# A change to a kernel

A Trainium2 kernel in raw Bass. Each change is traced through the code before it is run; then its result is given, and at the end why.

## The inputs

From the reference program:

~~~python
kernel_name = 'mk_gps_d1_gnn_r8_2c2934'
~~~

The reference program's inputs, by name, type and shape:

~~~text
x: float32 [1250, 1024]
src: int32 [40000]
dst: int32 [40000]
edge_type_8: int32 [40000]
L0_gnn_weight: float32 [8, 1024, 1024]
L0_gnn_root: float32 [1024, 1024]
L0_gnn_bias: float32 [1024]
L0_gnn_w_gate: float32 [2048, 1024]
L0_gnn_b_gate: float32 [1024]
L0_mix_Wq: float32 [1024, 1024]
L0_mix_Wk: float32 [1024, 1024]
L0_mix_Wv: float32 [1024, 1024]
L0_mix_Wg: float32 [1024, 1024]
L0_mix_bg: float32 [1024]
L0_mix_Wo: float32 [1024, 1024]
L0_ffn_W_f: float32 [1024, 2048]
L0_ffn_b_f: float32 [1024]
L0_ffn_W_i: float32 [1024, 2048]
L0_ffn_b_i: float32 [1024]
L0_ffn_W_o: float32 [1024, 2048]
L0_ffn_b_o: float32 [1024]
L0_ffn_W_c: float32 [1024, 2048]
L0_ffn_b_c: float32 [1024]
~~~

## The kernel

This version passes the check below. Parts that the changes do not touch are left out, as marked.

~~~python
from contextlib import ExitStack
import concourse.bass as bass
from concourse import mybir
F32 = mybir.dt.float32
F32R = mybir.dt.float32r
BF16 = mybir.dt.bfloat16
I16 = mybir.dt.int16
I32 = mybir.dt.int32
ALU = mybir.AluOpType
ACT = mybir.ActivationFunctionType
AX = mybir.AxisListType
N = 1250
D = 1024
E = 40000
R = 8
T = 10
P = N // T
K = D // 128
H = 512
HEAD = 64
PAIRS = D // (2 * HEAD)
EC = E // P
B = R * T
CAP = 5
SLOTS = CAP * 128
MAX_ROUNDS = -(-E // SLOTS)
SORTED = E + (MAX_ROUNDS + 1) * SLOTS
KEY = 128
NO_ROW = 4096
LN_EPS = 1e-5
CB = 8
COUNTS = EC // CB
V_, G_, ROOT_, GATEX_, K_, Q_, O_ = range(7)
STAGES_A = 7
STORED = 4
INPUT_, CELL_, OUTPUT_ = range(3)
STAGES_E = 3
CONSTS = 3
TILE_IN = 32
KV_COPIES = 4
def is_first(i):
    return isinstance(i, int) and i == 0
def up(size):
    return (size + 31) // 32 * 32
OFFSETS_AT = (ROOT_, 2)
PLACES = 12
def sorted_beside(s, t):
    if t == T - 1:
        return 0, 0
    if s == V_ and t >= 1:
        return 3 * t - 3, 3 * t
    if s == G_:
        return 24 + 5 * t, 29 + 5 * t
    if s == ROOT_ and t < 2:
        return 69 + 6 * t, min(75 + 6 * t, B)
    return 0, 0
def counted_beside(s, t):
    if t == T - 1:
        return 0, 0
    if s == GATEX_ and t >= 1:
        return 3 * t - 3, 3 * t
    if s == K_:
        return min(24 + 2 * t, COUNTS), min(26 + 2 * t, COUNTS)
    return 0, 0
class Tally:
    def __init__(self, sem):
        self.sem, self.n = sem, 0
    def inc(self, instruction):
        self.n += 1
        instruction.then_inc(self.sem, 1)
    def wait(self, engine):
        engine.wait_ge(self.sem, self.n)
def build(nc, x, src, dst, edge_type, weight, root, bias, w_gate, b_gate, Wq, Wk, Wv, Wg, bg, Wo,
          W_i, b_i, W_o, b_o, W_c, b_c, out):
    with ExitStack() as ctx:
        def sem(name):
            return ctx.enter_context(nc.semaphore(name))
        def dram(name, shape, dt=F32):
            return nc.dram_tensor(name, shape, dt).ap()
# ... lines 80 to 89 left out
        def rows(t):
            return slice(t * P, (t + 1) * P)
        top = [up(nc.sbuf_base)]
        def at(offset, name, shape, dt=F32):
            return nc.alloc_sbuf_tensor_at(name, shape, dt, offset=offset)
        def put(name, shape, dt=F32):
            size = {F32: 4, F32R: 4, I32: 4, BF16: 2}[dt]
            for n in shape[1:]:
                size *= n
            a = at(top[0], name, shape, dt)
            top[0] += up(size)
            return a
        ident = put("ident", [128, 128])
        iota = put("iota", [128, P])
        meta = put("meta", [128, B + 8], I32)
        inv = put("inv", [128, B])
        ksum = put("ksum", [128, PAIRS, 2])
        stats = put("stats", [128, 16])
        den = put("den", [128, 16])
        ones2 = put("ones2", [128, 2])
        idx = put("idx", [128, 2, 8], I32)
        bias_at = top[0]
        bias_sb = put("bias_sb", [128, D])
        pay_at = top[0]
        pay = put("pay", [128, EC, 2], I32)
        pos = put("pos", [128, EC], I32)
        Whi = put("Whi", [128, K, D], F32R)
        Wlo = put("Wlo", [128, K, D], F32R)
        Wraw = put("Wraw", [128, K, D])
        free = top[0]
        aThi = put("aThi", [128, T, K, P], F32R)
        aTlo = put("aTlo", [128, T, K, P], F32R)
        io_at = top[0]
        io = put("io", [128, 2, D])
        res = put("res", [128, 2, D])
        small_at = top[0]
        kv = at(small_at, "kv", [128, PAIRS, 128])
        qT = at(small_at + 4096, "qT", [128, K, P])
        raw_edges = at(free + (T - 1) * K * P * 4, "raw_edges", [128, 3, EC], I32)
        top[0] = small_at
        bucket = put("bucket", [128, EC])
        node = put("node", [128, EC])
# ... lines 132 to 147 left out
        OH = put("OH", [128, 2, CAP, P], F32R)
        Ghi = put("Ghi", [128, 2, D], F32R)
        Glo = put("Glo", [128, 2, D], F32R)
        U = put("U", [128, T, D])
# ... lines 152 to 164 left out
        x1s = at(small_at, "x1s", [128, 2, D])
        ones = at(io_at, "ones", [128, P])
        before = at(io_at + 512, "before", [128, P])
        place = at(io_at + 1024, "place", [128, 2, EC])
        nobody = at(io_at + 1024 + 8 * EC, "nobody", [128, 2 * (SORTED - E) // 128], I32)
        acc = ctx.enter_context(nc.psum_tensor("acc", [128, 2, 2, H], F32))
        tp = ctx.enter_context(nc.psum_tensor("tp", [128, 2, H], F32))
        aux = ctx.enter_context(nc.psum_tensor("aux", [128, 2, H], F32))
        tpv = tp[:, :, 0:4 * P]
        turned_weight = (aux, tp)
        degrees = aux[0:P, 1, 256:256 + B]
        def as_blocks(a):
            return a.rearrange("p (h b) n -> p h (b n)", h=2)
        w_raw = [sem(f"w_raw{k}") for k in range(K)]
        w_hi, w_lo = sem("w_hi"), sem("w_lo")
        kstep = sem("kstep")
        x_in = [sem(f"x_in{i}") for i in range(2)]
        ln_done, xn_st = sem("ln_done"), [sem(f"xn_st{i}") for i in range(2)]
        turned, at_hi, at_lo = sem("turned"), sem("at_hi"), sem("at_lo")
        bias_in = sem("bias_in")
        evac = sem("evac")
        sig = sem("sig")
        res_st = [sem(f"res_st{i}") for i in range(2)]
        acc_st = [sem(f"acc_st{i}") for i in range(2)]
        neg, expd = sem("neg"), sem("expd")
        kv_done, kv_sb = sem("kv_done"), sem("kv_sb")
        q_turned, q_T, num_done, num_out, o_turned, ot_hi, ot_lo = (
            sem(n) for n in ("q_turned", "q_T", "num_done", "num_out", "o_turned", "ot_hi", "ot_lo"))
        const, edges_in, sent = sem("const"), sem("edges_in"), sem("sent")
        edges_made = sem("edges_made")
        dve_step, pool_step = sem("dve_step"), sem("pool_step")
        passed_dve, passed_pool = sem("passed_dve"), sem("passed_pool")
        sort_cum, sort_sum, sort_off, pos_done, scattered = (
            sem(n) for n in ("sort_cum", "sort_sum", "sort_off", "pos_done", "scattered"))
        cnt_oh, cnt_mm, inv_done, meta_done = (
            sem(n) for n in ("cnt_oh", "cnt_mm", "inv_done", "meta_done"))
        pay_in, tables = sem("pay_in"), sem("tables")
        u_in = sem("u_in")
        idx_ready, oh_ready = sem("idx_ready"), sem("oh_ready")
        raw_in = [sem(f"raw_in{c}") for c in range(CAP)]
        g_zero, g_hi, g_lo, agg = sem("g_zero"), sem("g_hi"), sem("g_lo"), sem("agg")
        mean_out, m_turned, mt_hi, mt_lo, acc_free = (
            sem(n) for n in ("mean_out", "m_turned", "mt_hi", "mt_lo", "acc_free"))
        kv_zero, sort_const, keybase_done, table_step = (
# ... lines 209 to 223 left out
        A_TILES = STAGES_A * T
# ... lines 225 to 227 left out
        def io_count(s, t):
            return TILE_IN * ({V_: 0, K_: 1, Q_: 2, O_: 3}[s] * (T // 2) + t // 2 + 1)
        LO_CREDIT, AGG_CREDIT, ACC_CREDIT = CAP, 2, 2
        block = ctx.enter_context(nc.Block())
        def move_tile(engine, to, source, signal):
            for part in (slice(0, P // 16 * 16), slice(P // 16 * 16, P)):
                engine.dma_start(to[part, :], source[part, :]).then_inc(signal, 16)
        @block.sync
        def _(sp):
            def load_w(stage, source):
                for k in range(K):
                    if stage:
                        sp.wait_ge(w_lo, K * (stage - 1) + k + 1)
                    sp.dma_start(Wraw[:, k, :], source[k * 128:(k + 1) * 128, :]).then_inc(w_raw[k], 16)
            def load_io(t, source):
                move_tile(sp, io[0:P, t % 2, :], source[rows(t), :], x_in[t % 2])
            def load_bias(source):
                sp.dma_start(bias_sb[0:P, :], source.rearrange("(o n) -> o n", o=1)
                             .to_broadcast([P, D])).then_inc(bias_in, 16)
            def store_tile(s, t):
                if s == G_:
                    sp.wait_ge(sig, t + 1)
                else:
                    sp.wait_ge(evac, s * T + t + 1)
                move_tile(sp, scratch_a[s][rows(t), :], res[0:P, t % 2, :], res_st[t % 2])
            load_io(0, x)
# ... lines 254 to 257 left out
            for s in range(STAGES_A):
                if s in biases_a:
                    if s > G_:
                        sp.wait_ge(evac, s * T)
                    load_bias(biases_a[s])
                if s > V_:
                    load_w(s + 1, weights_a[s + 1] if s + 1 < STAGES_A else weight[0])
                if s == Q_:
                    for t in range(2):
                        sp.wait_ge(kv_done, T - 1 + t)
                        load_io(t, g_d)
                if s == O_:
# ... lines 270 to 272 left out
                for t in range(T):
# ... lines 274 to 293 left out
                    if s == K_ and t >= 1 and t + 1 < T:
                        sp.wait_ge(kv_done, t)
                        load_io(t + 1, v_d)
                    if s == Q_ and t >= 1 and t + 1 < T:
                        sp.wait_ge(num_out, t)
                        load_io(t + 1, g_d)
                    if s == O_ and t >= 1 and t + 1 < T:
                        sp.wait_ge(evac, s * T + t)
                        load_io(t + 1, x)
                if s == STORED - 1:
                    for i in range(2):
                        sp.wait_ge(res_st[i], TILE_IN * STORED * (T // 2))
                        sp.wait_ge(xn_st[i], TILE_IN * (T // 2))
            def load_sums(first, last):
                for t in range(first, last):
                    move_tile(sp, U[0:P, t, :], ur_d[rows(t), :], u_in)
            sp.wait_ge(kstep, (A_TILES - 1) * K)
            load_sums(0, 3)
            sp.wait_ge(evac, A_TILES)
            sp.wait_ge(kstep, A_TILES * K)
            sp.wait_ge(acc_st[0], TILE_IN * (T // 2))
# ... lines 315 to 319 left out
            def load_relation(r, w0):
                for k in range(K):
                    sp.wait_ge(w_lo, w0 + k)
                    sp.dma_start(Wraw[:, k, :], all_w[bass.ds(r * D + k * 128, 128), :]).then_inc(w_raw[k], 16)
# ... lines 324 to 330 left out
            def load_gate_tile(t):
                for i, a in enumerate((zx_d, xn_d, acc_d)):
                    move_tile(sp, ld[t % 2][0:P, i, :], a[rows(t), :], ld_in[t % 2])
            def load_lstm_w(s, source):
                for m in range(K):
                    if s == 1:
                        sp.wait_ge(w2_lo, m + 1)
                    elif m == 0:
                        sp.wait_ge(w2_turned, K * (s - 1))
                    sp.dma_start(Wraw[:, m, :], source[m * 128:(m + 1) * 128, D:2 * D]).then_inc(w2_raw[m], 16)
# ... lines 341 to 343 left out
            def load_e(t, source):
                move_tile(sp, io[0:P, t % 2, :], source[rows(t), :], e_in[t % 2])
# ... lines 346 to 399 left out
        def _(pe):
            def split_product(slot, lhs_hi, lhs_lo, k, signal=kstep):
                first, last = k == 0, k == K - 1
                for a, w, start, stop in ((lhs_hi, Whi, first, False), (lhs_hi, Wlo, False, False),
                                          (lhs_lo, Whi, False, last)):
                    for h in range(2):
                        mm = nc.tensor.matmul(acc[0:P, slot, h, :], a, w[:, k, h * H:(h + 1) * H],
                                              start=start, stop=stop)
                mm.then_inc(signal, 1)
            def turn(source):
                for k in range(K):
                    tr = nc.tensor.transpose(tp[:, k // 4, (k % 4) * P:(k % 4 + 1) * P],
                                             source[:, k * 128:(k + 1) * 128], ident[0:P, 0:P])
                return tr
            def turn_x(t):
                pe.wait_ge(ln_done, t + 1)
                if t:
                    pe.wait_ge(at_lo, t)
                turn(io[0:P, t % 2, :]).then_inc(turned, 1)
            def kv_tile(t):
                pe.wait_ge(evac, K_ * T + t + 1)
                pe.wait_ge(x_in[t % 2], io_count(K_, t))
                for h in range(PAIRS):
                    cols = slice(h * 128, (h + 1) * 128)
                    nc.tensor.matmul(tp[:, h // 4, (h % 4) * 128:(h % 4 + 1) * 128], res[0:P, t % 2, cols],
                                     io[0:P, t % 2, cols], start=(t == 0 and h % 4 == 0), stop=(t == T - 1),
                                     skip_group_check=True)
                    mm = nc.tensor.matmul(aux[:, 0, 2 * h:2 * h + 2], res[0:P, t % 2, cols], ones2[0:P, :],
                                          start=(t == 0 and h == 0), stop=(t == T - 1), skip_group_check=True)
                mm.then_inc(kv_done, 1)
            def turn_q(t):
                pe.wait_ge(evac, Q_ * T + t + 1)
                if t == 0:
                    pe.wait_ge(kv_sb, KV_COPIES)
                else:
                    pe.wait_ge(ot_lo, t)
                turn(res[0:P, t % 2, :]).then_inc(q_turned, 1)
            def numerator(t):
                pe.wait_ge(q_T, t + 1)
                if t:
                    pe.wait_ge(num_out, t)
                for h in range(PAIRS):
                    nc.tensor.matmul(acc[0:P, t % 2, h // 4, (h % 4) * 128:(h % 4 + 1) * 128], qT[:, h, :],
                                     kv[:, h, :], start=True, stop=True)
                    mm = nc.tensor.matmul(aux[0:P, 1, 2 * h:2 * h + 2], qT[:, h, :], ksum[:, h, :],
                                          start=True, stop=True)
                mm.then_inc(num_done, 1)
            def turn_o(t):
                pe.wait_ge(num_out, t + 1)
                pe.wait_ge(q_T, t + 1)
                turn(res[0:P, t % 2, :]).then_inc(o_turned, 1)
            def sort_sums():
                pe.wait_ge(sort_cum, 1)
                pe.wait_ge(sort_const, 3)
                nc.tensor.matmul(aux[0:P, 1, 0:B], ones[0:P, :], per[0:P, :], start=True, stop=True)
                nc.tensor.matmul(aux[0:P, 1, 128:128 + B], before[0:P, :], per[0:P, :],
                                 start=True, stop=True).then_inc(sort_sum, 1)
            def count_step(n):
                pe.wait_ge(cnt_oh, 2 * (n + 1))
                for j in range(CB):
                    mm = nc.tensor.matmul(degrees, oh_node[0:P, j, :], oh_bucket[0:P, j, :],
                                          start=(n == 0 and j == 0), stop=(n == COUNTS - 1 and j == CB - 1))
                mm.then_inc(cnt_mm, 1)
            def sums(i, slot, blocks):
                for c in blocks:
# ... lines 465 to 472 left out
                    for part, start, stop in ((Ghi, c == 0, False), (Glo, False, c == CAP - 1)):
                        for h in range(2):
                            mm = nc.tensor.matmul(aux[0:P, h, :], OH[:, slot, c, :],
                                                  part[:, g, h * H:(h + 1) * H], start=start, stop=stop)
                    mm.then_inc(agg, 1)
            def turn_mean(i):
                pe.wait_ge(mean_out, i + 1)
                if not is_first(i):
                    pe.wait_ge(mt_lo, i)
                turn(mean[0:P, :]).then_inc(m_turned, 1)
            def beside_product(i, slot, k):
                if k % 2 == 0:
                    if k < 6:
                        sums(i, slot, range(k, min(k + 2, CAP)))
                    else:
                        turn_mean(i)
# ... lines 489 to 509 left out
            def tile_a(s, t):
# ... lines 511 to 515 left out
                elif q >= 2:
                    pe.wait_ge(evac, q - 1)
                if s == V_:
                    pe.wait_ge(at_lo, t + 1)
# ... lines 520 to 536 left out
            def bucket_step(i, slot, weight_count, last=False):
                for k in range(K):
                    if not last:
                        beside_product(i + 1, 1 - slot, k)
                    if k == 0:
                        pe.wait_ge(mt_lo, i + 1)
                        pe.wait_ge(acc_free, i + 1)
                    pe.wait_ge(w_lo, weight_count + k)
                    split_product(slot, mThi[:, slot, k, :], mTlo[:, slot, k, :], k)
            pe.wait_ge(evac, A_TILES)
            with pe.Fori(0, rounds) as rnd:
                i0 = rnd * B
# ... lines 549 to 563 left out
            def turn_u(t):
                if t == 0:
                    pe.wait_ge(b_out, 1)
                else:
                    pe.wait_ge(ut_lo, t)
                turn(U[0:P, t, :]).then_inc(u_turned, 1)
            def turn_weight(s, k):
                if k == 0:
                    for m in range(K):
                        pe.wait_ge(w2_raw[m], 16 * (s + 1))
                if k == 1:
                    pe.wait_ge(et_lo, 1 if s == 1 else T)
                if (s - 1) * K + k >= 2:
                    pe.wait_ge(w2_lo, K * s + k - 1)
                for m in range(K):
                    tr = nc.tensor.transpose(turned_weight[k % 2][:, m // 4, (m % 4) * 128:(m % 4 + 1) * 128],
                                             Wraw[:, m, k * 128:(k + 1) * 128], ident[:, :])
                tr.then_inc(w2_turned, 1)
            def turn_x1(t):
                pe.wait_ge(ln2_done, t + 1)
                if t == 0:
                    pe.wait_ge(ut_lo, T)
                else:
                    pe.wait_ge(et_lo, t)
                if t == 1:
                    pe.wait_ge(w2_lo, 2 * K)
                turn(io[0:P, t % 2, :]).then_inc(x1_turned, 1)
            turn_u(0)
            for t in range(T):
# ... lines 593 to 623 left out
        def _(act):
            def split_w(stage, k, raw_count, free_count, raw=w_raw, free=kstep, done=w_hi):
                act.wait_ge(raw[k], raw_count)
                if free_count is not None:
                    act.wait_ge(free, free_count)
                nc.scalar.copy(Whi[:, k, :], Wraw[:, k, :]).then_inc(done, 1)
            def split_w_a(s, blocks=range(K)):
                for k in blocks:
                    split_w(s, k, 16 * (s + 1), s * T * K - K + k + 1 if s else None)
            def at_tile(t):
                act.wait_ge(turned, t + 1)
                nc.scalar.copy(as_blocks(aThi[:, t, :, :]), tpv).then_inc(at_hi, 1)
            def turned_q(t):
                act.wait_ge(q_turned, t + 1)
                if t:
                    act.wait_ge(num_done, t)
                else:
                    act.wait_ge(kv_sb, KV_COPIES)
                nc.scalar.copy(as_blocks(qT[:, :, :]), tpv).then_inc(q_T, 1)
            def turned_o(t):
                act.wait_ge(o_turned, t + 1)
                nc.scalar.copy(as_blocks(aThi[:, t, :, :]), tpv).then_inc(ot_hi, 1)
            def hi_part(i, slot, c):
                act.wait_ge(raw_in[c], (i + 1) * 16)
                act.wait_ge(agg, i * CAP + (c + 1))
                nc.scalar.copy(Ghi[:, (slot * CAP + c) % 2, :], Graw[:, c, :]).then_inc(g_hi, 1)
            def means(i, b):
                act.wait_ge(agg, i * CAP + (CAP + AGG_CREDIT))
                if not is_first(i):
                    act.wait_ge(m_turned, i)
                nc.scalar.activation(mean[0:P, :], aux[0:P, :, :].rearrange("p h n -> p (h n)"), ACT.Copy,
                                     scale=inv[0:P, bass.ds(b, 1)]).then_inc(mean_out, 1)
            def turned_means(i, slot):
                act.wait_ge(m_turned, i + 1)
                act.wait_ge(kstep, A_TILES * K if is_first(i) else i * K + (A_TILES - 1) * K)
                nc.scalar.copy(as_blocks(mThi[:, slot, :, :]), tpv).then_inc(mt_hi, 1)
            def split_relation(stage, blocks):
                for k in blocks:
                    split_w(stage, k, (stage + 1) * 16, stage * (T * K) + (k + 1 - K))
            def round_start(i, stage):
                split_relation(stage, range(K))
                for c in range(CAP):
                    hi_part(i, 0, c)
                hi_part(i + 1, 1, 0)
                means(i, 0)
                hi_part(i + 1, 1, 1)
                turned_means(i, 0)
# ... lines 671 to 690 left out
            def relation_work(i, b, stage, first=False, last=False):
                bucket_work(i, 0, b, None if first else (stage, range(4, K)))
                bucket_work(i + 1, 1, b + 1)
                with act.Fori(1, T // 2 - 1) as tt:
                    bucket_work(i + tt * 2, 0, b + tt * 2)
                    bucket_work(i + tt * 2 + 1, 1, b + tt * 2 + 1)
                bucket_work(i + (T - 2), 0, b + (T - 2), left=1 if last else 2)
                if not last:
                    bucket_work(i + (T - 1), 1, b + (T - 1), early=(stage + 1, range(0, 2)), late=(stage + 1, range(2, 4)))
# ... lines 700 to 702 left out
            for s in range(STAGES_A):
                for t in range(T):
# ... lines 705 to 730 left out
                    if s == V_:
# ... lines 732 to 734 left out
                        nc.scalar.copy(res[0:P, t % 2, :], acc[0:P, t % 2, :, :].rearrange("p h n -> p (h n)")
                                       ).then_inc(evac, 1)
                    if s == G_:
                        act.wait_ge(evac, s * T + t + 1)
                        nc.scalar.activation(res[0:P, t % 2, :], res[0:P, t % 2, :], ACT.Sigmoid).then_inc(sig, 1)
                    if s in (K_, Q_):
                        act.wait_ge(neg, (s - K_) * T + t + 1)
                        nc.scalar.activation(res[0:P, t % 2, :], res[0:P, t % 2, :], ACT.Exp).then_inc(expd, 1)
                    if s == O_:
                        act.wait_ge(evac, s * T + t + 1)
                        move_tile(act, acc_d[rows(t), :], res[0:P, t % 2, :], acc_st[t % 2])
            act.wait_ge(meta_done, 2)
# ... lines 747 to 756 left out
            def u_tile(t):
                act.wait_ge(u_turned, t + 1)
                if t >= 2:
                    act.wait_ge(kstep2, K * (t - 1))
                nc.scalar.copy(as_blocks(uThi[:, t % 2, :, :]), tpv).then_inc(ut_hi, 1)
                if t >= 2:
                    act.wait_ge(x1_made, t - 1)
                nc.scalar.activation(th[0:P, t % 2, :], U[0:P, t, :], ACT.Tanh).then_inc(th_done, 1)
            def split_w_e(s):
                for k in range(K):
                    act.wait_ge(w2_turned, K * (s - 1) + k + 1)
                    act.wait_ge(kstep2, s * T * K - K + k + 1)
                    nc.scalar.copy(Whi[:, k, :], turned_weight[k % 2][:, :, :].rearrange("p h n -> p (h n)")
                                   ).then_inc(w2_hi, 1)
# ... lines 771 to 778 left out
            def x1_tile(t):
                act.wait_ge(x1_turned, t + 1)
                if t == 1:
                    for i in range(2):
                        act.wait_ge(x1_st[i], TILE_IN * (T // 2))
                nc.scalar.copy(as_blocks(aThi[:, t, :, :]), tpv).then_inc(et_hi, 1)
            x1_tile(0)
            split_w_e(1)
            for s in range(STAGES_E):
                for t in range(T):
# ... lines 789 to 793 left out
                    f = ACT.Tanh if s == CELL_ else ACT.Sigmoid
                    nc.scalar.activation(res[0:P, t % 2, :], res[0:P, t % 2, :], f).then_inc(e_act, 1)
                    if s == CELL_:
                        act.wait_ge(cell, t + 1)
                        nc.scalar.activation(res[0:P, t % 2, :], res[0:P, t % 2, :], ACT.Tanh).then_inc(cell_th, 1)
        @block.vector
        def _(dve):
            step = Tally(dve_step)
            def chain(instruction):
                step.inc(instruction)
                step.wait(dve)
            def split_w(k, count, hi=w_hi, done=w_lo):
                dve.wait_ge(hi, count)
                nc.vector.tensor_tensor(Wlo[:, k, :], Wraw[:, k, :], Whi[:, k, :].bitcast(F32),
                                        ALU.subtract).then_inc(done, 1)
            def inverse_sqrt(v, y, work):
                chain(nc.vector.tensor_scalar(v, v, LN_EPS, None, ALU.add))
                chain(nc.vector.tensor_scalar(y.bitcast(I32), v.bitcast(I32), 1, None, ALU.logical_shift_right))
                chain(nc.vector.tensor_scalar(y.bitcast(I32), y.bitcast(I32), -1.0, float(0x5F3759DF),
                                              ALU.mult, ALU.add))
                for _ in range(3):
                    chain(nc.vector.scalar_tensor_tensor(work, y, v, y, ALU.mult, ALU.mult))
                    chain(nc.vector.tensor_scalar(work, work, -0.5, 1.5, ALU.mult, ALU.add))
                    chain(nc.vector.tensor_tensor(y, y, work, ALU.mult))
            def layer_norm(a):
                for h in range(2):
                    step.inc(nc.vector.bn_stats(stats[0:P, 6 * h:6 * h + 6], a[:, h * H:(h + 1) * H]))
                step.wait(dve)
                chain(nc.vector.bn_aggr(stats[0:P, 12:14], stats[0:P, 0:12]))
                inverse_sqrt(stats[0:P, 13:14], stats[0:P, 14:15], stats[0:P, 0:1])
                return nc.vector.tensor_scalar(a, a, stats[0:P, 12:13], stats[0:P, 14:15],
                                               ALU.subtract, ALU.mult)
            def ln_x(t):
                dve.wait_ge(x_in[t % 2], io_count(V_, t))
                layer_norm(io[0:P, t % 2, :]).then_inc(ln_done, 1)
            def lo_of_turned(out_hi, out_lo, hi, count, done):
                dve.wait_ge(hi, count)
                nc.vector.tensor_tensor(as_blocks(out_lo), tpv, as_blocks(out_hi).bitcast(F32),
                                        ALU.subtract).then_inc(done, 1)
            def sort_bucket(b):
                chain(nc.vector.tensor_scalar(onehot_b[0:P, :], bucket[0:P, :], float(b), None, ALU.is_equal))
                chain(nc.vector.tensor_tensor_scan(scan[0:P, b % 2, :], onehot_b[0:P, :], onehot_b[0:P, :],
                                                   cum[0:P, b:b + 1], ALU.add, ALU.bypass))
                step.inc(nc.vector.copy_predicated(sel[0:P, :], onehot_b[0:P, :].bitcast(I16), scan[0:P, b % 2, :]))
                chain(nc.vector.tensor_copy(cum[0:P, b + 1:b + 2], scan[0:P, b % 2, EC - 1:EC]))
            def sort_offsets():
# ... lines 840 to 849 left out
                nc.vector.tensor_scalar(meta[0:P, B:B + 1], stats[0:P, 15:16], -0.4995, None,
                                        ALU.add).then_inc(meta_done, 1)
            def place_buckets(first, count):
                def offsets(b):
                    return nc.vector.tensor_scalar(place[0:P, b % 2, :], bucket[0:P, :], float(b),
                                                   off[0:P, b:b + 1], ALU.is_equal, ALU.mult)
                chain(offsets(first))
                for b in range(first, first + count):
                    if b + 1 < first + count:
                        step.inc(offsets(b + 1))
                    chain(nc.vector.tensor_tensor(sel[0:P, :], sel[0:P, :], place[0:P, b % 2, :], ALU.add))
                if first + count == B:
                    nc.vector.tensor_copy(pos[0:P, :], sel[0:P, :]).then_inc(pos_done, 1)
            def count_step(n):
                if n:
                    dve.wait_ge(cnt_mm, n)
                for out_oh, value, width in ((oh_node, node, P), (oh_bucket, bucket, B)):
                    nc.vector.tensor_tensor(
                        out_oh[0:P, :, :], value[0:P, n * CB:(n + 1) * CB].unsqueeze(2).to_broadcast([P, CB, width]),
                        iota[0:P, 0:width].unsqueeze(1).to_broadcast([P, CB, width]), ALU.is_equal).then_inc(cnt_oh, 1)
            def in_degrees():
                dve.wait_ge(cnt_mm, COUNTS)
                nc.vector.tensor_scalar(inv[0:P, :], degrees, 1.0, None, ALU.max).then_inc(inv_done, 1)
                dve.wait_ge(inv_done, 1)
                nc.vector.reciprocal(inv[0:P, :], inv[0:P, :]).then_inc(inv_done, 1)
            def product(slot):
                return acc[0:P, slot, :, :].rearrange("p h n -> p (h n)")
            def elu_plus_one(s, t):
                n = (s - K_) * T + t
                dve.wait_ge(kstep, K * (s * T + t + 1))
                nc.vector.tensor_scalar(res[0:P, t % 2, :], product(t % 2), 0.0, None, ALU.min).then_inc(neg, 1)
                dve.wait_ge(expd, n + 1)
                nc.vector.scalar_tensor_tensor(res[0:P, t % 2, :], product(t % 2), 0.0, res[0:P, t % 2, :],
                                               ALU.max, ALU.add).then_inc(evac, 1)
            def kv_to_sbuf():
                dve.wait_ge(kv_done, T)
                both = tp[:, :, :].rearrange("p h (b n) -> p (h b) n", n=128)
                for h in range(2):
                    part, cols = slice(h * HEAD, (h + 1) * HEAD), slice(h * HEAD, (h + 1) * HEAD)
                    nc.vector.tensor_copy(kv[part, :, cols], both[part, :, cols]).then_inc(kv_sb, 1)
                    nc.vector.tensor_copy(ksum[part, :, h], aux[part, 0, h:2 * PAIRS:2]).then_inc(kv_sb, 1)
            def attend(t):
                dve.wait_ge(num_done, t + 1)
                chain(nc.vector.tensor_scalar(den[0:P, :], aux[0:P, 1, 0:2 * PAIRS], 1e-6, None, ALU.max))
                chain(nc.vector.reciprocal(den[0:P, :], den[0:P, :]))
                heads = res[0:P, t % 2, :].rearrange("p (h e) -> p h e", e=HEAD)
                chain(nc.vector.scalar_tensor_tensor(
                    heads, product(t % 2).rearrange("p (h e) -> p h e", e=HEAD), float(HEAD) ** -0.5,
                    den[0:P, :].unsqueeze(2).to_broadcast([P, 2 * PAIRS, HEAD]), ALU.mult, ALU.mult))
                dve.wait_ge(x_in[t % 2], io_count(Q_, t))
                nc.vector.tensor_tensor(res[0:P, t % 2, :], res[0:P, t % 2, :], io[0:P, t % 2, :],
                                        ALU.mult).then_inc(num_out, 1)
            def free_res(s, t):
                q = s * T + t
                if s < STORED:
                    if q >= 2:
                        dve.wait_ge(res_st[t % 2], TILE_IN * (q // 2))
                elif s == K_:
                    if t < 2:
                        dve.wait_ge(res_st[t % 2], TILE_IN * STORED * T // 2)
                    else:
                        dve.wait_ge(kv_done, t - 1)
                elif s == Q_:
                    if t < 2:
                        dve.wait_ge(kv_done, T - 1 + t)
                    else:
                        dve.wait_ge(o_turned, t - 1)
# ... lines 917 to 920 left out
            def finish_tile(s, t):
                free_res(s, t)
                if s in (K_, Q_):
                    elu_plus_one(s, t)
                    return
                dve.wait_ge(kstep, K * (s * T + t + 1))
                if s == O_:
                    dve.wait_ge(x_in[t % 2], io_count(O_, t))
                    nc.vector.tensor_tensor(res[0:P, t % 2, :], product(t % 2), io[0:P, t % 2, :],
                                            ALU.add).then_inc(evac, 1)
                else:
                    dve.wait_ge(bias_in, 16 * s)
                    nc.vector.tensor_tensor(res[0:P, t % 2, :], product(t % 2), bias_sb[0:P, :],
                                            ALU.add).then_inc(evac, 1)
            def tables_of_round(rnd):
                dve.wait_ge(pay_in, (rnd + 1) * (16 * B))
                nc.vector.tensor_tensor(
                    loc_all[:, :, :], pay_all[:, :, :, 1], keybase[:, :].unsqueeze(2).to_broadcast([128, B, CAP]),
                    ALU.subtract).then_inc(table_step, 1)
                dve.wait_ge(table_step, rnd * 2 + 1)
                nc.vector.tensor_scalar(idx_all[:, :, :].bitcast(F32), loc_all[:, :, :], KEY - 0.5, float(NO_ROW),
                                        ALU.is_gt, ALU.mult).then_inc(table_step, 1)
                dve.wait_ge(table_step, rnd * 2 + 2)
                nc.vector.tensor_tensor(idx_all[:, :, :], idx_all[:, :, :].bitcast(F32), pay_all[:, :, :, 0],
                                        ALU.add).then_inc(tables, 1)
                dve.wait_ge(tables, rnd + 1)
            def edges_of_bucket(i, slot, b, first=False):
                if not first:
                    dve.wait_ge(agg, (i - 1) * CAP + AGG_CREDIT)
                    dve.sem_inc(passed_dve, 1)
                nc.vector.tensor_copy(idx[:, slot, 0:CAP].unsqueeze(1),
                                      idx_all[:, bass.ds(b, 1), :]).then_inc(idx_ready, 1)
                nc.vector.tensor_tensor(
                    OH[:, slot, :, :], loc_all[:, bass.ds(b, 1), :].rearrange("p o c -> p (o c)")
                    .unsqueeze(2).to_broadcast([128, CAP, P]),
                    iota[:, :].unsqueeze(1).to_broadcast([128, CAP, P]), ALU.is_equal).then_inc(oh_ready, 1)
            def lo_part(i, slot, c):
                g = (slot * CAP + c) % 2
                dve.wait_ge(g_hi, i * CAP + (c + 1))
                nc.vector.tensor_tensor(Glo[:, g, :], Graw[:, c, :], Ghi[:, g, :].bitcast(F32),
                                        ALU.subtract).then_inc(g_lo, 1)
            def lo_of_means(i, slot):
                dve.wait_ge(mt_hi, i + 1)
                nc.vector.tensor_tensor(as_blocks(mTlo[:, slot, :, :]), tpv,
                                        as_blocks(mThi[:, slot, :, :]).bitcast(F32), ALU.subtract).then_inc(mt_lo, 1)
            def u_add(i, slot, t):
                dve.wait_ge(kstep, i * K + (A_TILES + 1) * K)
                dve.sem_inc(passed_dve, 1)
                u = U[0:P, bass.ds(t, 1), :].rearrange("p o n -> p (o n)")
                nc.vector.tensor_tensor(u, product(slot), u, ALU.add).then_inc(acc_free, 1)
            def split_relation(stage, blocks):
                for k in blocks:
                    split_w(k, stage * K + (k + 1))
            def round_start(i, stage):
                edges_of_bucket(i, 0, 0, first=True)
                edges_of_bucket(i + 1, 1, 1, first=True)
                split_relation(stage, range(K))
                for c in range(CAP):
                    lo_part(i, 0, c)
                lo_part(i + 1, 1, 0)
                lo_part(i + 1, 1, 1)
                lo_of_means(i, 0)
# ... lines 983 to 1005 left out
            def relation_work(i, b, stage, first=False, last=False):
                bucket_work(i, 0, b, None if first else T - 1, None if first else (stage, range(4, K)))
                bucket_work(i + 1, 1, b + 1, 0, first=first)
                with dve.Fori(1, T // 2 - 1) as tt:
                    bucket_work(i + tt * 2, 0, b + tt * 2, tt * 2 - 1)
                    bucket_work(i + tt * 2 + 1, 1, b + tt * 2 + 1, tt * 2)
                bucket_work(i + (T - 2), 0, b + (T - 2), T - 3, left=1 if last else 2)
                if last:
                    bucket_work(i + (T - 1), 1, b + (T - 1), T - 2, left=0)
                else:
                    bucket_work(i + (T - 1), 1, b + (T - 1), T - 2, early=(stage + 1, range(0, 2)), late=(stage + 1, range(2, 4)))
            def split_stage(s, blocks):
                for k in blocks:
                    split_w(k, K * s + k + 1)
# ... lines 1020 to 1025 left out
            for s in range(STAGES_A):
                for t in range(T):
# ... lines 1028 to 1055 left out
                    if (s, t) == (O_, T - 3):
                        dve.wait_ge(kstep, (O_ * T + 6) * K)
                        dve.sem_inc(g_lo, LO_CREDIT)
                        edges_of_bucket(0, 0, 0, first=True)
                        edges_of_bucket(1, 1, 1, first=True)
                    if (s, t) == (O_, T - 2):
                        lo_part(0, 0, 0)
                        lo_part(0, 0, 1)
                    if (s, t) == (O_, T - 1):
                        lo_part(0, 0, 2)
                        lo_part(0, 0, 3)
                        split_relation(STAGES_A, range(0, 2))
                        lo_part(0, 0, 4)
                        split_relation(STAGES_A, range(2, 4))
                        lo_part(1, 1, 0)
                        lo_part(1, 1, 1)
                        split_relation(STAGES_A, range(4, 6))
                    if s >= Q_ and 2 <= n < T + 2:
                        lo_of_turned(aThi[:, n - 2, :, :], aTlo[:, n - 2, :, :], ot_hi, n - 1, ot_lo)
                    if t == T - 1 and s + 1 < STAGES_A:
                        split_stage(s + 1, range(0, 5))
                    if s >= Q_ and 1 <= n < T + 1:
                        attend(n - 1)
                    if t == T - 1 and s + 1 < STAGES_A:
                        split_stage(s + 1, range(5, 6))
                    if s != V_:
                        finish_tile(s, t)
                    if t == T - 1 and s + 1 < STAGES_A:
                        split_stage(s + 1, range(6, K))
                    if (s, t) == (O_, T - 1):
                        lo_of_means(0, 0)
                        split_relation(STAGES_A, range(6, K))
            dve.wait_ge(meta_done, 2)
            rounds = dve.value_load(meta[0:1, B:B + 1], min_val=1, max_val=MAX_ROUNDS)
            with dve.Fori(0, rounds) as rnd:
                i0 = rnd * B
                stage0 = rnd * R + STAGES_A
                relation_work(i0, 0, stage0, first=True)
                with dve.Fori(1, R - 1) as r:
                    relation_work(i0 + r * T, r * T, stage0 + r)
                relation_work(i0 + (R - 1) * T, (R - 1) * T, stage0 + (R - 1), last=True)
                u_add(i0 + (B - 1), 1, T - 1)
                with dve.If(rnd + 1 < rounds):
                    tables_of_round(rnd + 1)
                    round_start(i0 + B, stage0 + R)
                    dve.sem_inc(passed_dve, 1)
            dve.wait_ge(acc_free, rounds * B + ACC_CREDIT)
            dve.sem_inc(b_out, 1)
            def u_lo(t):
                lo_of_turned(uThi[:, t % 2, :, :], uTlo[:, t % 2, :, :], ut_hi, t + 1, ut_lo)
            def gate(t):
                s = t % 2
                dve.wait_ge(kstep2, K * (t + 1))
                dve.wait_ge(ld_in[s], 3 * TILE_IN * (t // 2 + 1))
                zx, att = ld[s][0:P, 0, :], ld[s][0:P, 2, :]
                nc.vector.tensor_tensor(zx, product(s), zx, ALU.add).then_inc(c_evac, 1)
                dve.wait_ge(less_xn, 2 * (t + 1))
                dve.wait_ge(c_evac, t + 1)
                chain(nc.vector.tensor_tensor(th[0:P, s, :], th[0:P, s, :], zx, ALU.mult))
                nc.vector.tensor_tensor(zx, th[0:P, s, :], att, ALU.add).then_inc(x1_made, 1)
            def ln_x1(t):
                dve.wait_ge(e_in[t % 2], TILE_IN * (t // 2 + 1))
                layer_norm(io[0:P, t % 2, :]).then_inc(ln2_done, 1)
            def x1_lo(t):
                lo_of_turned(aThi[:, t, :, :], aTlo[:, t, :, :], et_hi, t + 1, et_lo)
            def split_w_e(s, blocks=range(K)):
                for k in blocks:
                    dve.wait_ge(w2_hi, K * s + k + 1)
                    nc.vector.tensor_tensor(
                        Wlo[:, k, :], turned_weight[k % 2][:, :, :].rearrange("p h n -> p (h n)"),
                        Whi[:, k, :].bitcast(F32), ALU.subtract).then_inc(w2_lo, 1)
# ... lines 1127 to 1142 left out
            def finish_gate(s, t):
# ... lines 1144 to 1149 left out
                dve.wait_ge(kstep2, K * (T + q + 1))
                nc.vector.tensor_tensor(a, product(t % 2), bias_sb[0:P, :], ALU.add).then_inc(e_evac, 1)
                if s == INPUT_:
                    return
                dve.wait_ge(e_act, q + 1)
                dve.wait_ge(e_in[t % 2], TILE_IN * (s * (T // 2) + t // 2 + 1))
                if s == CELL_:
                    nc.vector.tensor_tensor(a, a, io[0:P, t % 2, :], ALU.mult).then_inc(cell, 1)
                else:
                    chain(nc.vector.tensor_tensor(a, a, io[0:P, t % 2, :], ALU.mult))
                    dve.wait_ge(x1s_in[t % 2], TILE_IN * (t // 2 + 1))
                    nc.vector.tensor_tensor(a, a, x1s[0:P, t % 2, :], ALU.add).then_inc(out_made, 1)
            for s in range(STAGES_E):
                for t in range(T):
# ... lines 1164 to 1171 left out
        def _(pool):
            step = Tally(pool_step)
            def chain(instruction):
                step.inc(instruction)
                step.wait(pool)
            step.inc(nc.gpsimd.memset(ident[:, :], 0.0))
            nc.gpsimd.iota(iota[:, :], pattern=[[1, P]], base=0, channel_multiplier=0,
                           allow_small_or_imprecise_dtypes=True).then_inc(const, 1)
            nc.gpsimd.memset(ones2[:, :], 1.0).then_inc(const, 1)
            step.wait(pool)
            nc.gpsimd.affine_select(out=ident[:, :], in_=ident[:, :], pattern=[[-1, 128]], base=0,
# ... lines 1183 to 1191 left out
            chain(nc.gpsimd.tensor_scalar(part[0], bucket[0:P, :], float(-P), None, ALU.mult))
            step.inc(nc.gpsimd.tensor_tensor(node[0:P, :], node[0:P, :], part[0], ALU.add))
            chain(nc.gpsimd.tensor_copy(part[1], raw_edges[0:P, 2, :]))
            chain(nc.gpsimd.tensor_scalar(part[1], part[1], float(T), None, ALU.mult))
            chain(nc.gpsimd.tensor_tensor(bucket[0:P, :], bucket[0:P, :], part[1], ALU.add))
            step.inc(nc.gpsimd.tensor_copy(pay[0:P, :, 0], raw_edges[0:P, 0, :]))
            chain(nc.gpsimd.tensor_scalar(part[0], bucket[0:P, :], float(KEY), None, ALU.mult))
            chain(nc.gpsimd.tensor_tensor(part[0], part[0], node[0:P, :], ALU.add))
            nc.gpsimd.tensor_copy(pay[0:P, :, 1], part[0]).then_inc(edges_made, 1)
            pool.wait_ge(turned, T)
            for i in range(2):
                pool.wait_ge(xn_st[i], TILE_IN * (T // 2))
            nc.gpsimd.memset(ones[:, :], 1.0).then_inc(sort_const, 1)
            nc.gpsimd.memset(before[:, :], 1.0).then_inc(sort_const, 1)
            step.inc(nc.gpsimd.memset(nobody[:, :], 1 << 20))
            pool.wait_ge(sort_const, 2)
            nc.gpsimd.affine_select(out=before[:, :], in_=before[:, :], pattern=[[1, P]], base=0,
                                    channel_multiplier=-1, compare_op=ALU.is_gt, fill=0.0).then_inc(sort_const, 1)
            step.wait(pool)
            pool.dma_start(sorted_d[E:SORTED, :].rearrange("(p n) c -> p (n c)", p=128),
                           nobody[:, :]).then_inc(sent, 16)
            pool.wait_ge(pos_done, 1)
            for j in range(EC):
                pool.indirect_dma_start(sorted_d, bass.IndirectOffsetOnAxis(ap=pos[0:P, j:j + 1], axis=0),
                                        pay[0:P, j, :], None).then_inc(scattered, 16)
            pool.wait_ge(evac, STORED * T)
            nc.gpsimd.iota(keybase[:, :], pattern=[[KEY, B]], base=0, channel_multiplier=0,
                           allow_small_or_imprecise_dtypes=True).then_inc(keybase_done, 1)
            def load_payloads(rnd):
                with pool.Fori(0, B) as b:
                    first = pool.value_load(meta[0:1, bass.ds(b, 1)], min_val=0, max_val=E) + rnd * SLOTS
                    pool.dma_start(pay_all[:, bass.ds(b, 1), :, :].rearrange("p o c e -> p (o c e)"),
                                   sorted_d[bass.ds(first, SLOTS), :].rearrange("(p c) e -> p (c e)", p=128)
                                   ).then_inc(pay_in, 16)
            pool.wait_ge(scattered, 16 * EC)
            pool.wait_ge(sent, 16)
            pool.wait_ge(meta_done, 2)
            load_payloads(0)
            pool.wait_ge(kstep, (O_ * T + 6) * K)
            nc.gpsimd.memset(Graw[:, :, :], 0.0).then_inc(g_zero, 1)
            pool.wait_ge(g_zero, 1)
            rounds = pool.value_load(meta[0:1, B:B + 1], min_val=1, max_val=MAX_ROUNDS)
            with pool.Fori(0, rounds) as rnd:
                with pool.Fori(0, B // 2) as m:
# ... lines 1236 to 1248 left out
            for t in range(T):
                s = t % 2
                xn, att = ld[s][0:P, 1, :], ld[s][0:P, 2, :]
                pool.wait_ge(ld_in[s], 3 * TILE_IN * (t // 2 + 1))
                nc.gpsimd.tensor_tensor(att, att, xn, ALU.add).then_inc(less_xn, 1)
                pool.wait_ge(th_done, t + 1)
                nc.gpsimd.tensor_tensor(th[0:P, s, :], th[0:P, s, :], xn, ALU.subtract).then_inc(less_xn, 1)
def kernel(**inputs):
# ... lines 1257 to 1264 left out
    for name in names:
        a = np.ascontiguousarray(inputs[name])
        arrays[f"in_{name}"] = a
        args.append(nc.dram_tensor(f"in_{name}", a.shape, mybir.dt.from_np(a.dtype), kind="ExternalInput").ap())
    args.append(nc.dram_tensor("out_x", [N, D], F32, kind="ExternalOutput").ap())
# ... lines 1270 to 1273 left out
~~~

## The check

Each version is built for the chip and then run in the instruction-level simulator with its race detector on. The run must end, and the outputs must be finite and agree with the reference within bounds. A version can fail by a data race, a semaphore race, a deadlock, NaN or inf, wrong values, a read of memory that it has not written, or a refusal by the build. The simulator fills memory that was never written with NaN and refuses most reads of bytes that still belong to an earlier tile. The race detector takes semaphore waits and drains, with what follows from them, as order. Queue order serves between TensorE's matmuls and transposes, except in the row-tile case below; on another engine it does not order a compute instruction's write after an earlier compute instruction's read, whatever the distance. It also counts as data races, when nothing orders them, two engines on one PSUM bank and 32-partition quadrant, reads included; two matmuls from different row tiles of one tiling mode into one bank and quadrant; and two Pool instructions in which different Q7 cores both read or both write the same 16 partitions, the cores being counted from each operand's start partition. A wait on an engine's compute instruction covers its earlier compute instructions. Most reads of SBUF or PSUM bytes last written under another tensor's name are refused, padding included.

## Change 1, to the kernel above

~~~diff
--- before.py
+++ after.py
@@ -110,6 +110,7 @@
         idx = put("idx", [128, 2, 8], I32)
         bias_at = top[0]
         bias_sb = put("bias_sb", [128, D])
+        k_total = at(bias_at, "k_total", [128, D])
         pay_at = top[0]
         pay = put("pay", [128, EC, 2], I32)
         pos = put("pos", [128, EC], I32)
@@ -187,6 +188,7 @@
         res_st = [sem(f"res_st{i}") for i in range(2)]
         acc_st = [sem(f"acc_st{i}") for i in range(2)]
         neg, expd = sem("neg"), sem("expd")
+        k_added = sem("k_added")
         kv_done, kv_sb = sem("kv_done"), sem("kv_sb")
         q_turned, q_T, num_done, num_out, o_turned, ot_hi, ot_lo = (
             sem(n) for n in ("q_turned", "q_T", "num_done", "num_out", "o_turned", "ot_hi", "ot_lo"))
@@ -421,11 +423,14 @@
                 pe.wait_ge(x_in[t % 2], io_count(K_, t))
                 for h in range(PAIRS):
                     cols = slice(h * 128, (h + 1) * 128)
-                    nc.tensor.matmul(tp[:, h // 4, (h % 4) * 128:(h % 4 + 1) * 128], res[0:P, t % 2, cols],
-                                     io[0:P, t % 2, cols], start=(t == 0 and h % 4 == 0), stop=(t == T - 1),
-                                     skip_group_check=True)
-                    mm = nc.tensor.matmul(aux[:, 0, 2 * h:2 * h + 2], res[0:P, t % 2, cols], ones2[0:P, :],
-                                          start=(t == 0 and h == 0), stop=(t == T - 1), skip_group_check=True)
+                    mm = nc.tensor.matmul(tp[:, h // 4, (h % 4) * 128:(h % 4 + 1) * 128], res[0:P, t % 2, cols],
+                                          io[0:P, t % 2, cols], start=(t == 0 and h % 4 == 0), stop=(t == T - 1),
+                                          skip_group_check=True)
+                if t == T - 1:
+                    pe.wait_ge(k_added, T)
+                    for h in range(PAIRS):
+                        mm = nc.tensor.matmul(aux[:, 0, 2 * h:2 * h + 2], k_total[0:P, h * 128:(h + 1) * 128],
+                                              ones2[0:P, :], start=True, stop=True)
                 mm.then_inc(kv_done, 1)
             def turn_q(t):
                 pe.wait_ge(evac, Q_ * T + t + 1)
@@ -881,6 +886,14 @@
                 dve.wait_ge(expd, n + 1)
                 nc.vector.scalar_tensor_tensor(res[0:P, t % 2, :], product(t % 2), 0.0, res[0:P, t % 2, :],
                                                ALU.max, ALU.add).then_inc(evac, 1)
+            def add_up_k(t):
+                dve.wait_ge(evac, K_ * T + t + 1)
+                if t == 0:
+                    nc.vector.tensor_copy(k_total[0:P, :], res[0:P, 0, :]).then_inc(k_added, 1)
+                else:
+                    dve.wait_ge(k_added, t)
+                    nc.vector.tensor_tensor(k_total[0:P, :], k_total[0:P, :], res[0:P, t % 2, :],
+                                            ALU.add).then_inc(k_added, 1)
             def kv_to_sbuf():
                 dve.wait_ge(kv_done, T)
                 both = tp[:, :, :].rearrange("p h (b n) -> p (h b) n", n=128)
@@ -1080,6 +1093,10 @@
                         split_stage(s + 1, range(5, 6))
                     if s != V_:
                         finish_tile(s, t)
+                    if s == K_:
+                        add_up_k(t)
+                    if s == K_:
+                        add_up_k(t)
                     if t == T - 1 and s + 1 < STAGES_A:
                         split_stage(s + 1, range(6, K))
                     if (s, t) == (O_, T - 1):
@@ -1214,7 +1231,7 @@
             for j in range(EC):
                 pool.indirect_dma_start(sorted_d, bass.IndirectOffsetOnAxis(ap=pos[0:P, j:j + 1], axis=0),
                                         pay[0:P, j, :], None).then_inc(scattered, 16)
-            pool.wait_ge(evac, STORED * T)
+            pool.wait_ge(kv_done, T)
             nc.gpsimd.iota(keybase[:, :], pattern=[[KEY, B]], base=0, channel_multiplier=0,
                            allow_small_or_imprecise_dtypes=True).then_inc(keybase_done, 1)
             def load_payloads(rnd):
~~~

### Trace

1. The diff, hunk by hunk.
- SBUF: `k_total = at(bias_at, "k_total", [128, D])`, the same 4096 bytes per partition as `bias_sb`; `top[0]` does not move.
- Semaphore `k_added` is new.
- `kv_tile`: the eight ones2 matmuls into `aux[:, 0, 2h:2h+2]` leave the per-tile loop. At t = 9 only, PE waits `k_added` >= T = 10 and issues eight matmuls on `k_total`, `start=True, stop=True`. `mm` is now also the `tp` matmul.
- DVE: new `add_up_k(t)`.
- DVE main loop: `if s == K_: add_up_k(t)` stands twice after `finish_tile(s, t)`.
- Pool: the wait before the `keybase` iota goes from `evac` >= 40 to `kv_done` >= 10.

2. Legality of the operands. `k_total[0:P, h*128:(h+1)*128]` is fp32, 125 partitions by 128 columns, stationary; `ones2[0:P, :]` is 125 by 2, moving. The output is `aux[:, 0, 2h:2h+2]`, 128 partitions by 2 columns in one bank. Both operands start at partition 0, and the vector operands are SBUF fp32 of width 1024. Nothing here is illegal. The size does not change.

3. Do eight `start=True` matmuls in one bank harm each other? Each one clears the bank's written bits, but per the Trainium skill's PSUM page that clears bits and not data. Each column pair is written once and nothing accumulates afterwards, so the sums stay. This closes on `start=True, stop=True` with disjoint columns `2h:2h+2`. The `tp` accumulation is in other banks and keeps its own flags.

4. Does the first write of `k_total` collide with reads of `bias_sb`? The last bias read among the stored stages is GATEX_, t = 9, by DVE with `evac` = 40. K_ takes the `elu_plus_one` branch and reads no bias. `add_up_k(0)` waits `evac` >= K_*T + 1 = 41, incremented by DVE's own `scalar_tensor_tensor` after that bias read, and a wait on an instruction covers the engine's earlier ones. This closes. The list `biases_a` is left out, so whether any later load falls in this window is not traced.

5. Trip t = 0 of the doubled call. `finish_tile(K_, 0)` ends with `evac` = 41. Call one waits 41 and issues `tensor_copy(k_total, res[.., 0, ..])`, `k_added` going to 1. Call two waits 41, already met, and issues the same copy, `k_added` going to 2. Both write the same bytes with the same values. Between them is no wait on the first copy. The values do not suffer from this pair alone.

6. Trip t = 1. `finish_tile` waits `expd` and ends with `evac` = 42. Call one waits `evac` >= 42, which comes from an instruction behind both copies, so the copies are covered. It then waits `k_added` >= 1 and issues `k_total = k_total + res[1]`, with `k_added` going to 3 on completion.
Call two waits `evac` >= 42, met, and `dve.wait_ge(k_added, t)` with t = 1, met since trip 0 (value 2). It then issues `tensor_tensor(k_total, k_total, res[1])`, which reads `k_total`.
Question: does anything order this read after call one's write? The `evac` increment precedes call one, and the `k_added` threshold 1 is met by the first copy. Completion of call one would need a wait for 3. No wait provides it. The Trainium skill's VectorE page says the DRAIN between instructions does not make a same-engine read-after-write safe, with tail columns read stale. Call two also writes the bytes that call one reads, and queue order does not serve for that on DVE. Here are two accesses to the same SBUF with no order.

7. A middle trip, t = 5. Ten increments precede it. Call one waits `k_added` >= 5 and `evac` >= 46; the latter covers all of trips 0 to 4. Call two has the same thresholds, both already met, while call one may be in flight. The same pair repeats at every t from 1 to 9.

8. Last trip and the PE side. At t = 9 the total rises from 18 to 20. PE waits `evac` >= K_*T + 10 = 50, then `pe.wait_ge(k_added, T)`, a threshold of 10. Ten increments exist after trip 4. So the latest DVE instruction that PE is known to be behind is the one giving `evac` = 50, which precedes both adds of trip 9. PE's matmuls read `k_total` while DVE may still write it for t = 9. That is a second unordered pair, across engines.

9. Values, even with all accesses in program order. Trip 0 copies twice, leaving res[0] once. Trips 1 to 9 add each tile twice. The sum is K0 + 2(K1 + ... + K9), close to double the intended one. `ksum` feeds `den`, whose reciprocal scales `heads` in `attend`; the numerator in `tp` is not doubled, so attention is nearly halved. That is a finite wrong result, seen only when outputs are compared at the end.

10. Reuse of `res`. Adds at t read `res[t % 2]`; the next write of that half is `elu_plus_one` at t + 2. `add_up_k(t+1)` has waited on `evac` K_*T + t + 2, from an instruction behind both adds of t, so those reads are done. For Q_, t = 1, the `expd` wait of Q_, t = 0 follows ACT's wait on a DVE `neg` issued behind the adds of K_, t = 9. This closes too.

11. Can anything hang? The `k_added` threshold 10 is reached with 20 increments available. DVE's adds need `evac`, which DVE raises itself, and the `k_added` values of earlier trips. Pool now waits `kv_done` >= 10, raised by `kv_tile(9)`, which needs `x_in`, `evac` and `k_added`; none of the printed waits among these needs `keybase`. The placement of the `kv_tile` calls is within left-out lines. No cycle shows.

12. Is `k_added` a semaphore race? Only DVE increments it, by 1, and it is never cleared. The increments come from one in-order engine, so each threshold is met by a definite increment. The counts are simply too low for the doubled adds; the unordered thing is the data.

13. The Pool hunk. `kv_done` = 10 follows PE's reads of `k_total`, and PE's last matmul carries the increment. The `keybase` address is in left-out lines; if it lies over `k_total`, the second add of K_, t = 9 is also not covered by that wait. That depends on an unseen line and is not needed.

14. Weighing. Met first: the K_-stage pair on DVE over `k_total` at t = 1 (with the back-to-back copies of t = 0 just before), present on every schedule because call two's waits are already satisfied. Next comes PE's read of `k_total` against the last adds. The almost doubled key sum would show only at the final comparison. The forecast is a data race on `k_total`.

Verdict before the run: it fails with a data race (chance of passing: 2 in 100).

### Result

The version failed with a data race.

~~~text
RaceCondition: Single-core race (core 0)
WRITE(k_total_59) without proper synchronization with prior op WRITE(k_total_59) which is DVE instruction #786, but this WRITE is only synchronized with DVE instructions through #785.
Prior Instruction I-12053 : DVE TensorCopy wait:S[evac]>=41 out=[dt.float32@k_total_59_set:[[1024, 125], [1, 1024]]] in=[dt.float32@res_68_set:[[2048, 125], [1, 1024]]]  update:S[k_added]++1
Current Instruction I-12055 : DVE TensorCopy wait:S[evac]>=41 out=[dt.float32@k_total_59_set:[[1024, 125], [1, 1024]]] in=[dt.float32@res_68_set:[[2048, 125], [1, 1024]]]  update:S[k_added]++1
~~~

## Trying a fix

Step 5 found the pair: I-12053 and I-12055 are the two `tensor_copy` calls of `add_up_k(0)`, both behind only `evac` >= 41. The doubled `if s == K_:` call is the fault; waiting between copies would leave the sums doubled, so one call must go.

~~~diff
--- before.py
+++ after.py
@@ -1096,6 +1096,4 @@
                     if s == K_:
                         add_up_k(t)
-                    if s == K_:
-                        add_up_k(t)
                     if t == T - 1 and s + 1 < STAGES_A:
                         split_stage(s + 1, range(6, K))
~~~

With one call per tile, `k_added` rises to exactly 10. The add of tile t waits for count t, so it follows the previous write, and PE's threshold of 10 covers the last add. Each tile enters the sum once, so `ksum` is right again. The `evac` waits still protect `res`. The remaining risk is the shared space at `bias_at`: a left-out tensor or load there could touch `k_total` during K_, though the printed bias waits make that unlikely. Chance of passing: 90 in 100.

The patched version passed the check.

The run confirms that the second call was the fault, and ten `k_added` updates now match PE's wait for `T`. The patch cures the fault, adds no order and gives up no part of the change. The forecast's "the printed bias waits make that unlikely" leaned on left-out lines; the pass shows no such conflict. The Pool hunk was not tested alone, and the patched version was not run on a chip.

## Why change 1 failed

The check's rule decides the case: queue order does not serve between two DVE writes of the same bytes, so a wait or an explicit drain has to stand between them. Before the change DVE kept no such sum; PE accumulated it in `aux`, where queue order serves. On a chip the two equal copies would hardly do harm. From t = 1 the second add could read stale data, by the Trainium skill's VectorE page.

The trace in hindsight. The forecast of a data race on `k_total` was right. The message names the pair of copies that step 5 had found ("Between them is no wait on the first copy"). Step 14 ranked the pairs the wrong way: "Met first: the K_-stage pair on DVE over `k_total` at t = 1" is false, since the race stopped the run at the t = 0 copies. The counts recompute: 10 increments before t = 5, 18 before t = 9, 20 in all. The early PE read of step 8 and the doubled sum of step 9 are absent from the patched version, with ten increments against a wait for 10. Steps 4, 11 and 13 lean in part on left-out lines and mark it.

To carry over. When a change adds a helper on an engine other than TensorE, with waits counted per trip, count its calls per trip: a second call finds its thresholds already met, so its writes and reads of the accumulator are unordered with the first call's.
